# Group norm, LoRA QKV attention with relative positions, output projection

A Trainium2 kernel in raw Bass, and a series of changes to it. Each change is traced through the code, then its result is given.

`prepare` loads the weights, merges the LoRA products into them, scales them by powers of two and splits them into `w_hi` and `w_lo` halves in fp16. `attend` then works on pairs of images: `PHASE1` and `phase2` build one list of steps each for PE, ScalarE and VectorE, which interleaves the Q, K and V products, scores, probabilities and output projection of neighbouring pairs with the normalisation of the next pair. PE writes the products of the ring kinds into the three PSUM banks of `ring`; `ring_bank` picks the bank and `ring_before` finds the step whose reader PE must wait for. ScalarE and VectorE carry results on to SBUF, GpSimd works on operands in SBUF, and the sync block loads images, moves operands between partitions and stores outputs. Most dependences between engines in `attend` are semaphore counts of the form increments per pair times pair number plus step.

## The inputs

The reference program's inputs, by name, type and shape:

~~~text
x: float32 [64, 14, 14, 768]
L0_conv_qkv_w: float32 [2304, 768]
L0_conv_qkv_b: float32 [2304]
L0_conv_proj_w: float32 [768, 768]
L0_conv_proj_b: float32 [768]
L0_conv_la_q: float32 [4, 768]
L0_conv_lb_q: float32 [768, 4]
L0_conv_la_v: float32 [4, 768]
L0_conv_lb_v: float32 [768, 4]
L0_conv_rel_pos_h: float32 [27, 64]
L0_conv_rel_pos_w: float32 [27, 64]
~~~

## The kernel

This version passes the check below. Parts that the changes do not touch are left out, as marked.

~~~python
from contextlib import ExitStack
import concourse.bass as bass
from concourse import mybir
F32 = mybir.dt.float32
F16 = mybir.dt.float16
U32 = mybir.dt.uint32
ALU = mybir.AluOpType
ACT = mybir.ActivationFunctionType
AX = mybir.AxisListType
RMAX = bass.bass_isa.ReduceOp.max
B, H, W, C = 64, 14, 14, 768
NH, HD = 12, 64
LORA = 4
GROUPS = 32
EPS = 1e-5
PAIRS = B // 2
TOK = H * W
HALF = TOK // 2
NT = 2 * TOK
CT = C // 128
HP = NH // 2
GP = C // GROUPS // CT
SW = H * 2 * HP
RC = 3
RCH = (H + RC - 1) // RC
REL_ONE = 4096.0
REL_EXP = float(8.0 / REL_ONE)
SCALE = HD ** -0.5
PHASE1 = [("Q", 0, 0), ("S", 1, 5, 1), ("T", 1, 5, 0), ("N", 1, 5, 1), ("P", 1, 4, 1),
          ("Q", 0, 1), ("Q", 0, 2), ("P", 1, 5, 0), ("T", 1, 5, 1), ("Q", 0, 3), ("P", 1, 5, 1), ("Q", 0, 4),
          ("Q", 0, 5), ("Y", 1, 0), ("R", 0, 0), ("Y", 1, 1), ("Z", 1, 0), ("R", 0, 1),
          ("Y", 1, 2), ("Z", 1, 1), ("R", 0, 2), ("Y", 1, 3), ("Z", 1, 2), ("R", 0, 3), ("R", 0, 4),
          ("K", 0, 0), ("Z", 1, 3), ("Y", 1, 4), ("Y", 1, 5), ("Z", 1, 4),
          ("S", 0, 0, 0), ("N", 0, 0, 0), ("V", 0, 0), ("Z", 1, 5), ("VX", 0, 0)]
NEXT = {
    "pe": [("", "X0 X1", "", "X2"),
            ("", "X3 X4", "", "X5"),
            ("", "G0", "", "G1"),
            ("", "", "", ""),
            ("", "", "", "")],
    "act": [("", "X0 X1", "", "X2"),
            ("", "X3 X4", "", "X5"),
            ("", "", "", "G1"),
            ("", "H0", "", ""),
            ("H1", "H2", "", "")],
    "dve": [("", "", "X0 X1", "X2"),
            ("", "", "X3 X4", "X5 M0"),
            ("", "G0", "", "G1"),
            ("H0", "", "H1", ""),
            ("H2", "", "", "")],
}
def phase2(engine):
    out = []
    for hp in range(1, HP):
        h = hp - 1
        next_pair = [[(s[0], -1, int(s[1])) for s in part.split()] for part in NEXT[engine][h]]
        big, scores = ("K", 0, hp), ("S", 0, h, 1)
        out += [scores, big] if engine == "dve" else [big, scores]
        out += [("T", 0, h, 0), ("N", 0, h, 1)] + next_pair[0]
        if h:
            out.append(("P", 0, h - 1, 1))
        out += [("V", 0, hp)] + next_pair[1] + [("S", 0, hp, 0), ("T", 0, h, 1), ("N", 0, hp, 0)] + next_pair[2]
        out += [("P", 0, h, 0), ("VX", 0, hp)] + next_pair[3]
    return out
MIDDLE = PHASE1 + phase2("pe")
ACT_ORDER = PHASE1 + phase2("act")
DVE_ORDER = [PHASE1[1], PHASE1[0]] + PHASE1[2:] + phase2("dve")
RING_KINDS = ("Q", "K", "V", "VX", "R", "Y", "Z", "X", "G")
RING_STEPS = [s for s in MIDDLE if s[0] in RING_KINDS]
PER_PAIR = {"Q": 6, "K": 6, "V": 6, "VX": 6, "R": RCH, "Y": 6, "Z": 6, "X": 6, "G": 2}
def ring_bank(step):
    n = RING_STEPS.index(step)
    return (n + (n >= RING_STEPS.index(("Q", 0, 2))) + (n >= RING_STEPS.index(("Q", 0, 4)))) % 3
def ring_before(order, before, n):
    bank = ring_bank(order[n])
    for s in reversed(order[:n]):
        if s[0] in RING_KINDS and ring_bank(s) == bank:
            return s, 0
    for s in reversed(before):
        if s[0] in RING_KINDS and ring_bank(s) == bank:
            return s, 1
    return None, 0
class Turn:
    def __init__(self, q, par, half):
        self.q, self.par, self.half = q, par, half
    def of(self, old):
        if old == 0:
            return self
        if self.par == 0:
            return Turn(self.q - old, 1, self.half - (1 if old == 1 else 0))
        return Turn(self.q - old, 0, self.half + (1 if old == -1 else 0))
def wait(eng, sem, per, q, k):
    if isinstance(q, int):
        if per * q + k > 0:
            eng.wait_ge(sem, per * q + k)
    else:
        eng.wait_ge(sem, q * per + k)
def walk(eng, steps, middle, loop_pairs):
    first = [s for s in middle if s[1] != 1]
# ... lines 100 to 110 left out
def build(nc, x, qkv_w, qkv_b, proj_w, proj_b, la_q, lb_q, la_v, lb_v, rel_h, rel_w, out, pairs=PAIRS):
    V, A, T, G = nc.vector, nc.scalar, nc.tensor, nc.gpsimd
    with ExitStack() as keep:
        def sb(stack, name, shape, dt):
            return stack.enter_context(nc.sbuf_tensor(name, shape, dt))
        w_hi = sb(keep, "w_hi", [128, CT, 4 * C], F16)
        w_lo = sb(keep, "w_lo", [128, CT, 4 * C], F16)
        rt_hi = sb(keep, "rt_hi", [128, 2, H, 64], F16)
        rt_lo = sb(keep, "rt_lo", [128, 2, H, 64], F16)
        k_one = sb(keep, "k_one", [128, 2, 2, NT], F16)
        k_two = sb(keep, "k_two", [128, 2, 2, NT], F16)
        ident = sb(keep, "ident", [128, 128], F32)
        gmean = sb(keep, "gmean", [128, 128], F32)
        bias = sb(keep, "bias", [128, 24], F32)
        pw = sb(keep, "pw", [128, 5], F32)
        inv = sb(keep, "inv", [128, 5], F32)
        exp_scale = sb(keep, "exp_scale", [128, 1], F32)
        neg_scale = sb(keep, "neg_scale", [128, 1], F32)
        rel_scale = sb(keep, "rel_scale", [128, 1], F32)
        rel_hi_scale = sb(keep, "rel_hi_scale", [128, 1], F32)
        y_scale = sb(keep, "y_scale", [128, 1], F32)
        prepare(nc, locals())
        attend(nc, locals(), pairs)
    return nc
def prepare(nc, g):
    V, A, T, G, sb = g["V"], g["A"], g["T"], g["G"], g["sb"]
    w_hi, w_lo, rt_hi, rt_lo, k_one = g["w_hi"], g["w_lo"], g["rt_hi"], g["rt_lo"], g["k_one"]
    ident, gmean, bias, pw, inv = g["ident"], g["gmean"], g["bias"], g["pw"], g["inv"]
    NR = 2 * H - 1
    with ExitStack() as own:
        stage = sb(own, "stage", [128, 24, C], F32)
        la = sb(own, "la", [LORA, 2, C], F32)
        lbT = sb(own, "lbT", [LORA, 2, C], F32)
        rel = sb(own, "rel", [NR, 2, 2, HD], F32)
        pick = sb(own, "pick", [NR, H, H], F32)
        rel16 = sb(own, "rel16", [128, 2, 2, TOK], F16)
        onehot = sb(own, "onehot", [128, TOK], F16)
        mx = sb(own, "mx", [128, 5], F32)
        bmx = sb(own, "bmx", [128, 4], F32)
        top = sb(own, "top", [128, 5], F32)
        expo = sb(own, "expo", [128, 5], U32)
        tmp = sb(own, "tmp", [128, 1], F32)
        mask = sb(own, "mask", [128, 1], F32)
        ring = own.enter_context(nc.psum_tensor("prep_ring", [128, 4, 512], F32))
        lora_ps = own.enter_context(nc.psum_tensor("lora_ps", [128, 4, 512], F32))
        sem = lambda name: own.enter_context(nc.semaphore(name))
        w_in = [sem(f"w_in{i}") for i in range(4)]
        small_in, merged, lora_done = sem("small_in"), sem("merged"), sem("lora_done")
        pool_step, consts_made, maxima, reduced, scaled = (
            sem("pool_step"), sem("consts_made"), sem("maxima"), sem("reduced"), sem("scaled"))
        dve_step = sem("dve_step")
        turned, hi_made, lo_made = sem("turned"), sem("hi_made"), sem("lo_made")
        rel_ps_done, rel_hi_made, rel_lo_made = sem("rel_ps_done"), sem("rel_hi_made"), sem("rel_lo_made")
        turns = [(grp, t, CT * grp + j) for grp in range(4) for t in range(CT) for j in (0, 3)]
        lora_tiles = list(range(0, CT)) + list(range(2 * CT, 3 * CT))
        block = own.enter_context(nc.Block())
        @block.sync
        def _(sp):
            for i, src in enumerate([g["qkv_w"][0:C], g["qkv_w"][C:2 * C], g["qkv_w"][2 * C:3 * C], g["proj_w"]]):
                sp.dma_start(stage[:, CT * i:CT * i + CT, :],
                             src.rearrange("(j p) c -> p j c", p=128)).then_inc(w_in[i], 16)
        @block.scalar
        def _(act):
            act.dma_start(la[:, 0, :], g["la_q"]).then_inc(small_in, 16)
            act.dma_start(la[:, 1, :], g["la_v"]).then_inc(small_in, 16)
            act.dma_start(lbT[:, 0, :], g["lb_q"].rearrange("c r -> r c"),
                          allow_slow_non_contiguous=True).then_inc(small_in, 16)
            act.dma_start(lbT[:, 1, :], g["lb_v"].rearrange("c r -> r c"),
                          allow_slow_non_contiguous=True).then_inc(small_in, 16)
            act.dma_start(bias[:, 0:18], g["qkv_b"].rearrange("(j p) -> p j", p=128),
                          allow_slow_non_contiguous=True).then_inc(small_in, 16)
            act.dma_start(bias[:, 18:24], g["proj_b"].rearrange("(j p) -> p j", p=128),
                          allow_slow_non_contiguous=True).then_inc(small_in, 16)
            for copy in range(2):
                act.dma_start(rel[:, 0, copy, :], g["rel_h"]).then_inc(small_in, 16)
                act.dma_start(rel[:, 1, copy, :], g["rel_w"]).then_inc(small_in, 16)
            act.wait_ge(scaled, 1)
            for n, (grp, t, j0) in enumerate(turns):
# ... lines 189 to 196 left out
        def _(pool):
            count = [0]
            def step(ins):
                count[0] += 1
                ins.then_inc(pool_step, 1)
                pool.wait_ge(pool_step, count[0])
# ... lines 203 to 215 left out
            for quad in range(4):
                view = onehot[:, :].rearrange("p (h w) -> p h w", h=H)
                pattern = [[-1, H], [0, W]] if quad % 2 == 0 else [[0, H], [-1, W]]
                for part in range(2):
                    step(G.affine_select(out=view, in_=view, compare_op=ALU.not_equal, fill=REL_ONE,
                                         base=-(32 * quad + 16 * part), pattern=pattern, channel_multiplier=1))
            step(G.memset(mask[:, :], 0.0))
            for at in range(16, 128, 16):
                step(G.affine_select(out=mask[:, :], in_=mask[:, :], compare_op=ALU.is_ge,
                                     fill=float(at // 16 % 2), base=at - 1, pattern=[[0, 1]],
                                     channel_multiplier=-1))
            G.memset(mx[:, :], 0.0).then_inc(consts_made, 1)
            pool.wait_ge(maxima, 1)
            G.partition_all_reduce(top[:, :], mx[:, :], 128, RMAX).then_inc(reduced, 1)
            pool.wait_ge(reduced, 1)
            for slot in range(2):
                for image in range(2):
                    keys = slice(TOK * image, TOK * image + TOK)
                    step(G.tensor_copy(k_one[64:128, slot, 0, keys], onehot[64:128, :]))
                    step(G.tensor_copy(k_one[0:64, slot, 1, keys], onehot[0:64, :]))
        @block.vector
        def _(dve):
            count = [0]
            def step(ins):
                count[0] += 1
                ins.then_inc(dve_step, 1)
                dve.wait_ge(dve_step, count[0])
            V.memset(expo[:, :], 0x7F800000)
            V.memset(rt_hi[:, :, :, :], 0.0)
            step(V.memset(rt_lo[:, :, :, :], 0.0))
            for n, j in enumerate(lora_tiles):
                dve.wait_ge(w_in[j // CT], 16)
                dve.wait_ge(lora_done, n + 1)
                V.tensor_tensor(stage[:, j, :].rearrange("p (a c) -> p a c", a=2),
                                stage[:, j, :].rearrange("p (a c) -> p a c", a=2),
                                lora_ps[:, 2 * (n % 2):2 * (n % 2) + 2, 0:384], ALU.add).then_inc(merged, 1)
            dve.wait_ge(merged, 12)
            dve.wait_ge(consts_made, 1)
            dve.wait_ge(w_in[1], 16)
            dve.wait_ge(w_in[3], 16)
            dve.wait_ge(small_in, 16 * 10)
            for i in range(4):
                V.tensor_reduce(mx[:, i:i + 1], stage[:, CT * i:CT * i + CT, :], AX.XY, ALU.max,
                                apply_absolute_value=True)
                V.tensor_reduce(bmx[:, i:i + 1], bias[:, CT * i:CT * i + CT], AX.X, ALU.max,
                                apply_absolute_value=True)
            step(V.tensor_reduce(mx[0:NR, 4:5], rel[:, :, 0, :], AX.XY, ALU.max, apply_absolute_value=True))
            step(V.tensor_tensor(mx[:, 0:3], mx[:, 0:3], bmx[:, 0:3], ALU.max))
            V.tensor_scalar(mx[:, :], mx[:, :], 1e-30, None, ALU.max).then_inc(maxima, 1)
            dve.wait_ge(reduced, 1)
            step(V.tensor_tensor(pw[:, :].bitcast(U32), top[:, :].bitcast(U32), expo[:, :], ALU.bitwise_and))
            step(V.tensor_scalar(tmp[:, :], pw[:, 4:5], 0.125, None, ALU.mult))
            step(V.tensor_tensor(pw[:, 1:2], pw[:, 1:2], tmp[:, :], ALU.max))
            step(V.reciprocal(inv[:, :], pw[:, :]))
            for i in range(3):
                step(V.tensor_scalar(bias[:, CT * i:CT * i + CT], bias[:, CT * i:CT * i + CT],
                                     inv[:, i:i + 1], None, ALU.mult))
            step(V.scalar_tensor_tensor(g["exp_scale"][:, :], pw[:, 0:1], SCALE, pw[:, 1:2], ALU.mult, ALU.mult))
            step(V.tensor_scalar(g["neg_scale"][:, :], g["exp_scale"][:, :], -1.0, None, ALU.mult))
            step(V.scalar_tensor_tensor(g["rel_scale"][:, :], pw[:, 4:5], REL_EXP, inv[:, 1:2], ALU.mult, ALU.mult))
            step(V.tensor_tensor(g["rel_hi_scale"][:, :], g["rel_scale"][:, :], mask[:, :], ALU.mult))
            step(V.tensor_tensor(g["y_scale"][:, :], pw[:, 3:4], pw[:, 2:3], ALU.mult))
# ... lines 278 to 294 left out
        @block.tensor
        def _(pe):
            pe.wait_ge(small_in, 16 * 10)
            pe.wait_ge(pool_step, 7)
            for n, j in enumerate(lora_tiles):
                if n >= 2:
                    pe.wait_ge(merged, n - 1)
                which, jj = n // CT, n % CT
                for half in range(2):
                    last = T.matmul(lora_ps[:, 2 * (n % 2) + half, 0:384],
                                    lbT[:, which, 128 * jj:128 * jj + 128],
                                    la[:, which, 384 * half:384 * half + 384], start=True, stop=True)
                last.then_inc(lora_done, 1)
            pe.wait_ge(merged, 12)
            for ax in range(2):
                last = T.matmul(lora_ps[:, ax, 0:TOK], rel[:, ax, :, :].rearrange("r c d -> r (c d)"),
                                pick[:, :, :].rearrange("r a b -> r (a b)"), start=True, stop=True)
            last.then_inc(rel_ps_done, 1)
            pe.wait_ge(w_in[1], 16)
            pe.wait_ge(w_in[3], 16)
            for n, (grp, t, j0) in enumerate(turns):
                if n >= 4:
                    pe.wait_ge(lo_made, n - 3)
                for i in range(3):
                    if grp < 3:
                        src = stage[:, j0 + i, :].rearrange("p (a b) -> p b a", b=CT)[:, t, :]
                    else:
                        src = stage[:, j0 + i, 128 * t:128 * t + 128]
                    last = T.transpose(ring[:, n % 4, 128 * i:128 * i + 128], src, ident[:, :])
                last.then_inc(turned, 1)
def attend(nc, g, pairs):
# ... lines 326 to 333 left out
    with ExitStack() as own:
        S = lambda name, shape, dt: sb(own, name, shape, dt)
        sem = lambda name: own.enter_context(nc.semaphore(name))
        x_sb = S("x_sb", [HALF, 2, 4, C], F32)
        xT = S("xT", [128, CT, NT], F32)
        xn_hi = S("xn_hi", [128, 2, CT, NT], F16)
        xn_lo = S("xn_lo", [128, 2, CT, NT], F16)
        q_one = S("q_one", [128, 2, HP, NT], F16)
        q_two = S("q_two", [128, 2, HP, NT], F16)
# ... lines 343 to 357 left out
        row_inv = S("row_inv", [HALF, 2, 4], F32)
        stats = S("stats", [128, 2, CT, 6], F32)
        mean_var = S("mean_var", [128, 2, 2], F32)
        mean = S("mean", [128, 2], F32)
# ... lines 362 to 365 left out
        ring = own.enter_context(nc.psum_tensor("ring", [128, 3, 512], F32))
        score = own.enter_context(nc.psum_tensor("score", [128, 2, 512], F32))
        pT = own.enter_context(nc.psum_tensor("pT", [128, 2, 512], F32))
        o_ps = own.enter_context(nc.psum_tensor("o_ps", [128, 512], F32))
        x_in = [sem("x_in0"), sem("x_in1")]
        y_out = [sem("y_out0"), sem("y_out1")]
        q_copied, rel_copied, k_copied = sem("q_copied"), sem("rel_copied"), sem("k_copied")
        y_sb_free = sem("y_sb_free")
        done = {k: sem(f"done_{k}") for k in RING_KINDS}
        read = {k: sem(f"read_{k}") for k in RING_KINDS}
        hi_made = {k: sem(f"hi_made_{k}") for k in ("Q", "K", "VX", "R")}
        scores_done, neg_max_made, exps_done, probs_ready = (
            sem("scores_done"), sem("neg_max_made"), sem("exps_done"), sem("probs_ready"))
        pT_done, pT_hi_made, pT_lo_made = sem("pT_done"), sem("pT_hi_made"), sem("pT_lo_made")
        pv_done, o_hi_made, o_lo_made = sem("pv_done"), sem("o_hi_made"), sem("o_lo_made")
        row_max_made, row_inv_made = sem("row_max_made"), sem("row_inv_made")
        minus_half_made = sem("minus_half_made")
        stats_made, dev_made, rstd_made = sem("stats_made"), sem("dev_made"), sem("rstd_made")
        group_in, normed, xn_hi_made, xn_lo_made = sem("group_in"), sem("normed"), sem("xn_hi_made"), sem("xn_lo_made")
        block = own.enter_context(nc.Block())
        @block.sync
        def _(sp):
            def load(turn):
                q = turn.q
                if not (isinstance(q, int) and q < 2):
                    wait(sp, read["Z"], 6, q - 2, 6)
                sp.dma_start(x_sb[:, turn.par], x_rows[q]).then_inc(x_in[turn.par], 16)
            def store(turn, m):
                wait(sp, read["Z"], 6, turn.q, m + 1)
                sp.dma_start(out_rows[turn.q][:, :, 128 * m:128 * m + 128],
                             y_sb[:, m % 2]).then_inc(y_out[m % 2], 16)
            def copy_q_hi(turn):
                wait(sp, hi_made["Q"], 6, turn.q, 6)
                sp.dma_start(q_two[64:128, 0], q_one[0:64, 0]).then_inc(q_copied, 16)
                sp.dma_start(q_two[0:64, 1], q_one[64:128, 1]).then_inc(q_copied, 16)
            def copy_rel(turn):
                wait(sp, read["R"], RCH, turn.q, RCH)
                for head in range(2):
                    for ax in range(2):
                        at = 64 * (1 - head) + 32 * ax
                        sp.dma_start(q_one[at:at + 32, head],
                                     rel_sb[64 * ax + 32 * head:64 * ax + 32 * head + 32]).then_inc(rel_copied, 16)
            def copy_k_hi(turn, k):
                wait(sp, hi_made["K"], 6, turn.q, k + 1)
                for head in range(2):
                    rows = slice(64 * head, 64 * head + 64)
                    sp.dma_start(k_two[rows, k % 2, head], k_one[rows, k % 2, head]).then_inc(k_copied, 16)
            def steps(phase, order, before, turn):
                if phase not in ("lead", "tail"):
                    copy_q_hi(turn)
                if phase not in ("lead", "first"):
                    for m in range(3):
                        store(turn.of(1), m)
                if phase not in ("lead", "tail"):
                    copy_rel(turn)
                    copy_k_hi(turn, 0)
                if phase not in ("lead", "first"):
                    for m in range(3, 6):
                        store(turn.of(1), m)
                if phase not in ("last", "tail"):
                    load(turn.of(-1))
                if phase not in ("lead", "tail"):
                    if phase != "first":
                        for slot in range(2):
                            wait(sp, y_out[slot], 48, turn.q, 0)
                    sp.sem_inc(y_sb_free, 1)
                    for k in range(1, HP):
                        copy_k_hi(turn, k)
            walk(sp, steps, MIDDLE, pairs - 2)
            for slot in range(2):
                sp.wait_ge(y_out[slot], 16 * 3 * pairs)
        @block.tensor
        def _(pe):
            def steps(phase, order, before, turn):
                for n, step in enumerate(order):
                    kind, old, k = step[:3]
                    t = turn.of(old)
                    if kind in RING_KINDS:
                        bank = ring_bank(step)
                        s, ago = ring_before(order, before, n)
                        if s is not None:
                            wait(pe, read[s[0]], PER_PAIR[s[0]], turn.q - ago - s[1], s[2] + 1)
                    if kind in ("Q", "K", "V"):
                        j = CT * "QKV".index(kind) + k
                        for c in range(CT):
                            if kind == "Q" and k == 0 and c % 2 == 0:
                                wait(pe, xn_lo_made, 3, t.q, c // 2 + 1)
                            for part, (w, xx) in enumerate(((w_hi, xn_hi), (w_hi, xn_lo), (w_lo, xn_hi))):
                                last = T.matmul(ring[:, bank, 0:NT], w[:, c, 128 * j:128 * j + 128],
                                                xx[:, t.par, c, :], start=(c == 0 and part == 0),
                                                stop=(c == CT - 1 and part == 2))
                        last.then_inc(done[kind], 1)
                    elif kind == "VX":
                        wait(pe, read["V"], 6, t.q, k + 1)
                        for i in range(4):
                            last = T.transpose(ring[0:HALF, bank, 128 * i:128 * i + 128],
                                               vT[:, k % 2, HALF * i:HALF * i + HALF], ident[:, :])
                        last.then_inc(done[kind], 1)
                    elif kind == "R":
                        if k == 0:
                            wait(pe, read["Q"], 6, t.q, 6)
                        T.matmul(ring[:, bank, 0:2], w_hi[:, 0, 0:128], w_hi[:, 0, 0:2], start=True, stop=True)
                        for i, row in enumerate(range(RC * k, min(RC * k + RC, H))):
                            for part, (tab, qq) in enumerate(((rt_hi, q_one), (rt_hi, q_two), (rt_lo, q_one))):
# ... lines 470 to 479 left out
                    elif kind == "S":
                        unit = 2 * k + step[3]
                        if unit == 0:
                            wait(pe, q_copied, 32, t.q, 32)
                            wait(pe, rel_copied, 64, t.q, 64)
                        wait(pe, read["K"], 6, t.q, k + 1)
                        wait(pe, k_copied, 192, t.q, 32 * k + 32)
                        wait(pe, exps_done, 12, t.q, unit)
                        c0 = TOK * step[3]
                        keys = slice(c0, c0 + TOK)
# ... lines 490 to 497 left out
                    elif kind == "T":
                        unit = 2 * k + step[3]
                        wait(pe, probs_ready, 12, t.q, unit + 1)
                        wait(pe, pT_lo_made, 12, t.q, unit)
                        for head in range(2):
                            for kh in range(2):
# ... lines 504 to 509 left out
                    elif kind == "P":
                        unit = 2 * k + step[3]
                        wait(pe, pT_lo_made, 12, t.q, unit + 1)
                        wait(pe, read["VX"], 6, t.q, k + 1)
                        if step[3] == 0:
                            wait(pe, o_lo_made, 6, t.q, k)
                        c0 = TOK * step[3]
                        for kh in range(2):
# ... lines 518 to 524 left out
                    elif kind == "Y":
                        if k == 0:
                            wait(pe, o_lo_made, 6, t.q, 6)
                        j = 3 * CT + k
                        for c in range(HP):
                            for part, (w, oo) in enumerate(((w_hi, o_hi), (w_hi, o_lo), (w_lo, o_hi))):
# ... lines 531 to 533 left out
                    elif kind == "Z":
                        wait(pe, read["Y"], 6, t.q, k + 1)
                        for i in range(4):
                            last = T.transpose(ring[0:HALF, bank, 128 * i:128 * i + 128],
                                               yT[:, k % 2, HALF * i:HALF * i + HALF], ident[:, :])
                        last.then_inc(done[kind], 1)
                    elif kind == "X":
                        if k == 0:
                            wait(pe, x_in[t.par], 16, t.half, 16)
                        for i in range(4):
                            src = x_sb[:, t.par, i, :].rearrange("p (a b) -> p b a", b=CT)[:, k, :]
                            last = T.transpose(ring[:, bank, HALF * i:HALF * i + HALF], src, ident[0:HALF, 0:HALF])
                        last.then_inc(done[kind], 1)
                    elif kind == "G":
                        wait(pe, group_in, 2, t.q, k + 1)
                        src = mean_var[:, :, 0] if k == 0 else spread[:, :]
                        T.matmul(ring[:, bank, 0:2], gmean[:, :], src, start=True, stop=True).then_inc(done[kind], 1)
            walk(pe, steps, MIDDLE, pairs - 2)
        @block.scalar
        def _(act):
            def steps(phase, order, before, turn):
                for step in order:
                    kind, old, k = step[:3]
                    t = turn.of(old)
                    bank = ring_bank(step) if kind in RING_KINDS else 0
                    if kind in ("Q", "K"):
                        wait(act, done[kind], 6, t.q, k + 1)
                        j = CT * "QK".index(kind) + k
                        for head in range(2):
                            rows = slice(64 * head, 64 * head + 64)
# ... lines 564 to 566 left out
                    elif kind == "V":
                        wait(act, done[kind], 6, t.q, k + 1)
                        A.activation(vT[:, k % 2, :], ring[:, bank, 0:NT], ACT.Copy).then_inc(read["V"], 1)
                    elif kind == "VX":
                        wait(act, done[kind], 6, t.q, k + 1)
                        if not (phase == "first" and k < 2):
# ... lines 573 to 575 left out
                    elif kind == "R":
                        wait(act, done[kind], RCH, t.q, k + 1)
                        wait(act, read["R"], RCH, t.q, max(k - 1, 0))
                        n = SW * min(RC, H - RC * k)
                        A.activation(rel_part[:, k % 2, 0:n], ring[:, bank, 0:n], ACT.Copy,
# ... lines 581 to 597 left out
                    elif kind == "P" and step[3] == 1:
                        wait(act, pv_done, 12, t.q, 2 * k + 2)
                        A.activation(o_hi[:, k, :], o_ps[:, 0:NT], ACT.Identity,
                                     bias=bias[:, 2 * CT + k:2 * CT + k + 1]).then_inc(o_hi_made, 1)
                    elif kind == "Y":
                        wait(act, done[kind], 6, t.q, k + 1)
                        if k >= 2:
                            wait(act, done["Z"], 6, t.q, k - 1)
                        A.activation(yT[:, k % 2, :], ring[:, bank, 0:NT], ACT.Identity,
                                     bias=bias[:, 3 * CT + k:3 * CT + k + 1],
                                     scale=y_scale[:, :]).then_inc(read["Y"], 1)
                    elif kind == "X":
# ... lines 610 to 619 left out
        def _(pool):
            def steps(phase, order, before, turn):
                for step in order:
                    if step[0] == "G" and step[2] == 1:
                        t = turn.of(step[1])
                        wait(pool, read["G"], 2, t.q, 2)
                        G.tensor_tensor(rstd[:, :], var_eps[:, :], minus_half[:, :], ALU.pow).then_inc(rstd_made, 1)
                    elif step[0] == "H":
                        t = turn.of(step[1])
                        wait(pool, xn_hi_made, 3, t.q, step[2] + 1)
                        two = slice(2 * step[2], 2 * step[2] + 2)
                        G.tensor_tensor(xn_lo[:, t.par, two], xT[:, two, :], xn_hi[:, t.par, two],
                                        ALU.subtract).then_inc(xn_lo_made, 1)
# ... lines 633 to 636 left out
        def _(dve):
            def steps(phase, order, before, turn):
                for n, step in enumerate(order):
                    kind, old, k = step[:3]
                    t = turn.of(old)
                    bank = ring_bank(step) if kind in RING_KINDS else 0
                    if kind in ("Q", "K"):
                        wait(dve, hi_made[kind], 6, t.q, k + 1)
                        j = CT * "QK".index(kind) + k
                        for head in range(2):
                            rows = slice(64 * head, 64 * head + 64)
# ... lines 648 to 654 left out
                        last.then_inc(read[kind], 1)
                    elif kind == "VX":
                        wait(dve, hi_made[kind], 6, t.q, k + 1)
                        V.tensor_tensor(v_lo[:, k % 2].rearrange("p a b -> p (a b)"), ring[0:HALF, bank, :],
# ... lines 659 to 676 left out
                    elif kind == "S":
                        unit = 2 * k + step[3]
                        wait(dve, scores_done, 12, t.q, unit + 1)
                        V.tensor_reduce(row_max[:, step[3], :],
                                        score[0:HALF, :, 0:2 * TOK].rearrange("p a (b k) -> p a b k", b=2),
                                        AX.X, ALU.max).then_inc(row_max_made, 1)
                        wait(dve, row_max_made, 12, t.q, unit + 1)
                        V.tensor_scalar(neg_max[:, step[3], :], row_max[:, step[3], :], neg_scale[0:HALF, :], None,
# ... lines 685 to 742 left out
_INS = ["x", "L0_conv_qkv_w", "L0_conv_qkv_b", "L0_conv_proj_w", "L0_conv_proj_b", "L0_conv_la_q",
        "L0_conv_lb_q", "L0_conv_la_v", "L0_conv_lb_v", "L0_conv_rel_pos_h", "L0_conv_rel_pos_w"]
def kernel(**inputs):
# ... lines 746 to 750 left out
    for name in _INS:
        a = np.ascontiguousarray(inputs[name])
        arrays[f"in_{name}"] = a
        args.append(nc.dram_tensor(f"in_{name}", a.shape, mybir.dt.from_np(a.dtype), kind="ExternalInput").ap())
    args.append(nc.dram_tensor("out_0", (B, H, W, C), F32, kind="ExternalOutput").ap())
# ... lines 756 to 759 left out
~~~

## The check

Each version is built for the chip and then run in the instruction-level simulator with its race detector on. The run must end, and the outputs must be finite and agree with the reference within bounds. A version can fail by a data race (a PSUM bank conflict among them), a semaphore race, a deadlock, NaN or inf, wrong values, a read of memory that it has not written, or a refusal by the build. The simulator fills memory that was never written with NaN and refuses most reads of bytes that still belong to an earlier tile.

## Change 1, to the kernel above

~~~diff
--- before.py
+++ after.py
@@ -243,7 +243,16 @@
             V.memset(expo[:, :], 0x7F800000)
             V.memset(rt_hi[:, :, :, :], 0.0)
             step(V.memset(rt_lo[:, :, :, :], 0.0))
+            dve.wait_ge(consts_made, 1)
+            def maximum(i):
+                V.tensor_reduce(mx[:, i:i + 1], stage[:, CT * i:CT * i + CT, :], AX.XY, ALU.max,
+                                apply_absolute_value=True)
             for n, j in enumerate(lora_tiles):
+                if n == CT:
+                    dve.wait_ge(w_in[1], 16)
+                    maximum(1)
+                    dve.wait_ge(w_in[3], 16)
+                    maximum(3)
                 dve.wait_ge(w_in[j // CT], 16)
                 dve.wait_ge(lora_done, n + 1)
                 V.tensor_tensor(stage[:, j, :].rearrange("p (a c) -> p a c", a=2),
~~~

The vector block now waits for `consts_made` before the LoRA merges and, halfway through them, reduces groups 1 and 3 of `stage` into `mx`; the later loop over four groups stays. Two things are to be checked: whether the gpsimd block can raise `consts_made` without a merge having happened, and whether both writes of `mx[:, 1:2]` and `mx[:, 3:4]` are ordered with each other and the memset.

`G.memset(mx[:, :], 0.0).then_inc(consts_made, 1)` stands ahead of `pool.wait_ge(maxima, 1)`. The steps printed before it, eight `affine_select`s over `onehot`, then a memset and seven `affine_select`s over `mask`, each wait on `pool_step` for a count that the block raises itself. `maxima` is raised by the vector block, behind the new wait. PE needs `pool_step` at 7 for its first LoRA product and then stops at `n == 2` for `merged` at 1. In the printed lines up to `consts_made`, the dependence runs from gpsimd to the merges only.

`lora_tiles` holds 0 to 5 and 12 to 17, so the merges change groups 0 and 2. Groups 1 and 3 are final once `w_in[1]` and `w_in[3]` reach 16, from loads issued without a wait, and both reductions of a column give equal values. The early ones follow `consts_made`, hence the memset. The later ones follow six more merges on VectorE's queue, which the Trainium skill's PSUM page calls strict FIFO, and `dve.wait_ge(merged, 12)`. `dve_step` counts are untouched.

Verdict: it passes the check.

Result: the version passed the check.

## Change 2, to the kernel above

~~~diff
--- before.py
+++ after.py
@@ -30,7 +30,7 @@
           ("Q", 0, 1), ("Q", 0, 2), ("P", 1, 5, 0), ("T", 1, 5, 1), ("Q", 0, 3), ("P", 1, 5, 1), ("Q", 0, 4),
           ("Q", 0, 5), ("Y", 1, 0), ("R", 0, 0), ("Y", 1, 1), ("Z", 1, 0), ("R", 0, 1),
           ("Y", 1, 2), ("Z", 1, 1), ("R", 0, 2), ("Y", 1, 3), ("Z", 1, 2), ("R", 0, 3), ("R", 0, 4),
-          ("K", 0, 0), ("Z", 1, 3), ("Y", 1, 4), ("Y", 1, 5), ("Z", 1, 4),
+          ("K", 0, 0), ("Z", 1, 3), ("Y", 1, 4), ("Z", 1, 4), ("Y", 1, 5),
           ("S", 0, 0, 0), ("N", 0, 0, 0), ("V", 0, 0), ("Z", 1, 5), ("VX", 0, 0)]
 NEXT = {
     "pe": [("", "X0 X1", "", "X2"),
~~~

The change swaps two neighbouring steps of `PHASE1`, so that `("Z", 1, 4)` comes before `("Y", 1, 5)` in every order derived from it. Two things are to be checked: whether `ring_bank` and `ring_before` still make each step wait for the last reader of its bank in `ring`, and whether each half of `yT` is written only after the transpose of its earlier contents.

Both steps are ring kinds, so they trade indices 21 and 22 of `RING_STEPS` and all other indices stay. From index 4 on `ring_bank` gives (n + 2) % 3: Z4 gets bank 2, Y5 bank 0. K0 at 18 holds bank 2, Z3 at 19 bank 0, Y4 at 20 bank 1. Searching the same list backwards, `ring_before` makes Z4 wait for `read["K"]` at 1, Y5 for `read["Z"]` at 4, V0 for `read["Y"]` at 5, Z5 for `read["Z"]` at 5 and VX0 for `read["Y"]` at 6, each within its own pair. `PHASE1` feeds all three orders, so every awaited step precedes its waiter.

ScalarE writes `yT[:, k % 2, :]`. Y5 overwrites half 1 after `done["Z"]` reaches 4; transposes complete in program order on PE, per the Trainium skill's TensorE page, so Z3, the earlier reader of half 1, is finished. Z4 reads half 0 after `read["Y"]` reaches 5, which Y4 raises. Y4 precedes both swapped steps and, of the `Z` steps, asks only for the first three, so no wait turns back on itself.

Verdict: it passes the check.

Result: the version passed the check.

## Change 3, to the kernel above

~~~diff
--- before.py
+++ after.py
@@ -27,11 +27,12 @@
 REL_EXP = float(8.0 / REL_ONE)
 SCALE = HD ** -0.5
 PHASE1 = [("Q", 0, 0), ("S", 1, 5, 1), ("T", 1, 5, 0), ("N", 1, 5, 1), ("P", 1, 4, 1),
-          ("Q", 0, 1), ("Q", 0, 2), ("P", 1, 5, 0), ("T", 1, 5, 1), ("Q", 0, 3), ("P", 1, 5, 1), ("Q", 0, 4),
-          ("Q", 0, 5), ("Y", 1, 0), ("R", 0, 0), ("Y", 1, 1), ("Z", 1, 0), ("R", 0, 1),
-          ("Y", 1, 2), ("Z", 1, 1), ("R", 0, 2), ("Y", 1, 3), ("Z", 1, 2), ("R", 0, 3), ("R", 0, 4),
-          ("K", 0, 0), ("Z", 1, 3), ("Y", 1, 4), ("Y", 1, 5), ("Z", 1, 4),
-          ("S", 0, 0, 0), ("N", 0, 0, 0), ("V", 0, 0), ("Z", 1, 5), ("VX", 0, 0)]
+          ("Q", 0, 1), ("T", 1, 5, 1), ("P", 1, 5, 0), ("Q", 0, 2), ("P", 1, 5, 1),
+          ("Q", 0, 3), ("Q", 0, 4), ("Y", 1, 0),
+          ("Q", 0, 5), ("Y", 1, 1), ("Z", 1, 0), ("Y", 1, 2), ("Z", 1, 1), ("R", 0, 0), ("Y", 1, 3),
+          ("Z", 1, 2), ("R", 0, 1), ("Y", 1, 4), ("Z", 1, 3), ("R", 0, 2), ("R", 0, 3),
+          ("Y", 1, 5), ("Z", 1, 4), ("R", 0, 4), ("K", 0, 0), ("Z", 1, 5), ("V", 0, 0), ("S", 0, 0, 0),
+          ("N", 0, 0, 0), ("VX", 0, 0)]
 NEXT = {
     "pe": [("", "X0 X1", "", "X2"),
             ("", "X3 X4", "", "X5"),
~~~

The change reorders `PHASE1`, interleaving the `Q`, `T`, `P`, `Y`, `Z` and `R` steps differently, and leaves `NEXT` and the sync block's `steps` alone. Two things are to be checked: whether the sync block's stores, `copy_rel` and `copy_k_hi` can proceed in their fixed sequence without a circular wait on `Z`, `R` or `K`, and whether `ring_before` covers every reuse of a `ring` bank.

The sync block runs `copy_q_hi`, stores 0 to 2, `copy_rel`, `copy_k_hi(turn, 0)` and stores 3 to 5. They wait for Q5, for Z0 to Z2 of the earlier pair, for all five `R` reads, for K0 and for Z3 to Z5. Counted over ring kinds, the new list puts Q5 at 6, Z2 at 13, R4 at 21, K0 at 22 and Z5 at 23. Of the two halves `y_sb[:, m % 2]`, Z3 and Z4 reuse those of stores 1 and 2, issued before `copy_rel`; Z5 reuses that of store 3, which needs R4 and K0, both ahead of Z5. `("S", 0, 0, 0)`, which waits for 32, 64 and 32 increments of the copies, follows Z5. No circle closes. The new list puts `("T", 1, 5, 1)` ahead of `("P", 1, 5, 0)`, as `phase2` already does with `("T", 0, h, 1)` and `("P", 0, h, 0)`.

`ring_bank` gives Q0 to Q4 banks 0, 1, 0, 1, 0, Y0 bank 1, Q5 bank 2, then rotates 0, 1, 2. `ring_before` searches the order itself: Q2 waits for `read["Q"]` at 1, Y0 at 4, Y1 at 5, VX0 for `read["K"]` at 1, and Q5 for the last bank-2 step in `before`. All three orders take this list, so each awaited reader comes earlier.

Verdict: it passes the check.

Result: the version passed the check.
